# A change to a kernel

A Trainium2 kernel in raw Bass. Each change is traced through the code before it is run; then its result is given, and at the end why.

## The inputs

From the reference program:

~~~python
kernel_name = 'mk_prb_d4_jaxref_r8_74c107'
~~~

The reference program's inputs, by name, type and shape:

~~~text
L0_attn_x: float32 [16, 256, 128]
L0_attn_W_qkv: float32 [384, 128]
L0_attn_b_qkv: float32 [384]
L0_ffn_Wr: float32 [128, 8]
L0_ffn_W1: float32 [8, 128, 512]
L0_ffn_W2: float32 [8, 512, 128]
L1_attn_log_lambda_raw: float32 [128]
L1_attn_Wb: float32 [128, 128]
L1_attn_bb: float32 [128]
L1_attn_Wc: float32 [128, 128]
L1_attn_bc: float32 [128]
L1_attn_gamma: float32 [128]
L1_attn_beta: float32 [128]
L1_ffn_router_W: float32 [128, 15]
L1_ffn_router_b: float32 [15]
L1_ffn_sW1: float32 [128, 128]
L1_ffn_sb1: float32 [128]
L1_ffn_sW2: float32 [128, 128]
L1_ffn_sb2: float32 [128]
L1_ffn_eW1: float32 [15, 128, 128]
L1_ffn_eb1: float32 [15, 128]
L1_ffn_eW2: float32 [15, 128, 128]
L1_ffn_eb2: float32 [15, 128]
L2_attn_Wq: float32 [128, 128]
L2_attn_Wk: float32 [128, 128]
L2_attn_Wv: float32 [128, 128]
L2_ffn_Wr: float32 [128, 8]
L2_ffn_br: float32 [8]
L2_ffn_W1: float32 [8, 128, 512]
L2_ffn_b1: float32 [8, 512]
L2_ffn_W2: float32 [8, 512, 128]
L2_ffn_b2: float32 [8, 128]
L3_attn_W_attn: float32 [128, 384]
L3_attn_b_attn: float32 [384]
L3_attn_W_proj: float32 [128, 128]
L3_attn_b_proj: float32 [128]
L3_ffn_w_gate: int32 [384, 128]
L3_ffn_w_up: int32 [384, 128]
L3_ffn_w_down: int32 [128, 384]
~~~

## The kernel

This version passes the check below. Parts that the changes do not touch are left out, as marked.

~~~python
from contextlib import ExitStack
import numpy as np
import concourse.bass as bass
from concourse import mybir
F32 = mybir.dt.float32
F16 = mybir.dt.float16
BF16 = mybir.dt.bfloat16
I32 = mybir.dt.int32
U32 = mybir.dt.uint32
ALU = mybir.AluOpType
ACT = mybir.ActivationFunctionType
AX = mybir.AxisListType
P = 128
B = 16
T = 256
NT = B * T // P
H = 16
# ... lines 18 to 21 left out
NJ = H // NG
NPAIR = H // 2
CAP = 1280
EPS = 1e-5
# ... lines 26 to 32 stand in the diff
FF = 512
NF = FF // P
HID = 384
NHC = HID // P
SORTED = (0, 2)
RING3 = 3
IN_FLIGHT = {0: 6, 2: 3}
RING_IN = max(IN_FLIGHT.values())
BLOCKS = {l: -(-((B * T * TOPK[l] + EXPERTS[l] * (P - 1)) // P) // IN_FLIGHT[l]) * IN_FLIGHT[l]
# ... lines 42 to 57 stand in the diff
        return 0, 0
    first = BLOCKS_A_TURN[layer] * (n - BLOCK_TURNS[layer][0])
    return first, max(0, min(BLOCKS_A_TURN[layer], BLOCKS[layer] - first))
def feed_forward_plan(layer):
# ... lines 62 to 68 left out
    for k in range(nh):
        pieces.append(("H", k))
        if m < ny and k >= need[m] + 1:
            pieces.append(("Y", m))
            m += 1
    pieces += [("Y", mm) for mm in range(m, ny)]
    return pieces, nh, ny, need
RING = {"S": "S", "M": "S", "V": "S", "P": "S", "R": "S", "Z": "S", "T": "T", "Q": "T",
# ... lines 77 to 83 stand in the diff
def turn_steps(layer, n):
    here, ahead, far, behind = (0 <= m < B for m in (n, n + 1, n + 2, n - 1))
    if layer in SORTED:
        nb, pieces = blocks_of(layer, n)[1], []
        for i in range(nb + 2 if nb else 0):
            pieces += [(kind, i - lag) for lag, kind in enumerate("XHY") if 0 <= i - lag < nb]
# ... lines 90 to 95 left out
    else:
        frame = []
        for h in range(H):
# ... lines 99 to 114 left out
            if layer == 0 and n in SEARCH_TURNS and h < SEARCHES_A_TURN * SEARCH_STEPS:
                k, part = divmod(h, SEARCH_STEPS)
# ... lines 117 to 121 left out
    slots, done, placed, steps = frame.count("F"), 0, 0, []
# ... lines 123 to 132 left out
    for kind, k in steps:
        ring = RING.get(kind)
# ... lines 135 to 139 left out
class Turn:
    def __init__(self, layer, n, loop=None):
        self.layer, self.n, self.loop = layer, n, loop
        self.steps = turn_steps(layer, n)
        self.par = n % 2
    def count(self, per, plus=0):
        if self.loop is None:
            return self.n * per + plus
        return self.loop * (2 * per) + (self.n * per + plus)
# ... lines 149 to 152 left out
    def use(self, ring):
        before = sum(ring_uses(self.layer, ring, m) for m in range(-2, self.n))
        if self.loop is None:
            return before
        return self.loop * (2 * ring_uses(self.layer, ring, self.n)) + before
def run_turns(eng, layer, body, unlooped=0, behind_first=None):
    last = B if layer == 1 else B + 1
# ... lines 160 to 169 left out
def settle(eng, sem):
    eng.sem_inc(sem, 1)
class Chain:
    def __init__(self, eng, sem):
        self.eng, self.sem, self.base, self.n = eng, sem, 0, 0
# ... lines 175 to 178 left out
    def wait(self, mark):
        self.eng.wait_ge(self.sem, mark)
    def link(self, ins):
        self.wait(self.mark(ins))
class TurnChain(Chain):
    def __init__(self, eng, sem, layer):
        super().__init__(eng, sem)
        self.total, self.counts = 0, {}
        self.loop_from, self.loop_to = LOOPS[layer]
    def enter(self, turn):
        self.turn = turn
        if turn.loop is None:
            self.base = self.total
        else:
# ... lines 193 to 198 stand in the diff
            assert self.n == self.counts[self.loop_from - 1], (self.n, self.counts)
            if self.turn.n == self.loop_from + 1:
# ... lines 201 to 203 left out
def build(nc, d, out):
    ctx = ExitStack()
    with ctx:
        def sb(name, shape, dt=F32):
            return ctx.enter_context(nc.sbuf_tensor(name, shape, dt))
# ... lines 209 to 211 left out
        def sem(name):
            if name not in sems:
                sems[name] = ctx.enter_context(nc.semaphore(name))
# ... lines 215 to 224 stand in the diff
        w1, w2 = {1: sb("w1_1", [P, 16, P])}, {1: sb("w2_1", [P, 16, P])}
        b1, b2 = {1: sb("b1_1", [P, 16])}, {1: sb("b2_1", [16, P])}
# ... lines 227 to 229 left out
        slot = sb("slot", [P, 2, NT], U32)
# ... lines 231 to 234 left out
        nend = sb("nend", [P, 8])
        ebf = sb("ebf", [P, MAXBLOCKS])
# ... lines 237 to 245 stand in the diff
        bq0 = sb("bq0", [P, 4])
        bv0 = sb("bv0", [P, P])
        rope0 = sb("rope0", [P, 4, T])
        wq2 = sb("wq2", [P, 3, P])
        rope2 = sb("rope2", [P, 2, B])
# ... lines 251 to 266 left out
        ident = sb("ident", [P, P])
# ... lines 268 to 276 left out
        MV = sb("MV", [P, NT, 2])
        vare = sb("vare", [P, NT])
        rstd = sb("rstd", [P, NT])
# ... lines 280 to 318 left out
        pS = psum("pS", [P, 2, 512])
        pT_ = psum("pT_", [P, 2, 512])
        pH = psum("pH", [P, 2, 512])
        pY = psum("pY", [P, 512])
        pO = psum("pO", [P, 512])
        xin = d["x"].rearrange("(t p) e -> p t e", p=P)
        xout = out.rearrange("b (c p) e -> p (b c) e", p=P)
# ... lines 326 to 331 stand in the diff
                       (maskb[:, :, :], d["c_mask"]), (identb[:, :], d["c_identb"]), (rank[:, :, :], d["c_rank"]),
# ... lines 333 to 344 left out
        full = {k: 16 * len(v) for k, v in loads.items()}
# ... lines 346 to 348 left out
        def y_before(layer, turn, m):
            at = [local for kind, k, local in turn.steps if kind == "Y" and k == m]
            return turn.use("Y") + at[0] + 1
        def place_in(turn, i):
            l, per = turn.layer, BLOCKS_A_TURN[turn.layer]
            ring = IN_FLIGHT[l]
            first = per * (turn.n - BLOCK_TURNS[l][0]) + i
            rounds = first // ring + 1
            return first % ring, rounds if turn.loop is None else turn.loop * (2 * per // ring) + rounds
        before_in = BLOCKS[0] // IN_FLIGHT[0]
        def tokens_in(turn, rounds):
# ... lines 360 to 367 stand in the diff
            steps = turn_steps(layer, n)
            at = [step[:2] for step in steps].index(("M", 0))
            return sum(RING.get(kind) == "S" for kind, _, _ in steps[at + 1:])
        block = ctx.enter_context(nc.Block())
        @block.tensor
        def _(pe):
            pe.wait_ge(sem("ld_id"), full["ld_id"])
            def phase_a(l):
                def turned(g):
# ... lines 377 to 383 stand in the diff
                    pe.wait_ge(sem("logits_copied"), PRIMED + min(l, 3) * (NT // 4) + g - 1)
                    for u in range(4):
                        t = 4 * g + u
                        ins = pe.matmul(pT_[:, g % 2, u * 16:u * 16 + EXPERTS[l]], XT[:, t * P:(t + 1) * P],
# ... lines 388 to 394 left out
            def hidden(l, turn, k, use, s):
                pe.wait_ge(s("H_free"), PRIMED + use - (0 if l == 3 and k == 0 else 1))
# ... lines 397 to 401 left out
                ins.then_inc(s("H_full"), 1)
            def project(l, turn, m, use, local, s):
                need = plans[l][3]
                pe.wait_ge(s("H_free"), PRIMED + turn.use("H") + need[m] + 1)
                pe.wait_ge(s("Y_free"), PRIMED + use + 1 - Y_BANKS[l])
                yb = y_bank(l, local)
                if l == 1:
                    for half in range(2):
                        shared = 2 * m + half == 15
                        if shared:
                            pe.wait_ge(s("T_free"), PRIMED + turn.use("T") + 1)
# ... lines 413 to 457 left out
            def take_turn(turn):
# ... lines 459 to 462 left out
                for at, (kind, k, local) in enumerate(turn.steps):
# ... lines 464 to 470 left out
                    elif kind == "W":
                        yb = y_bank(l, local)
                        pe.wait_ge(s("Y_free"), PRIMED + use_y + local + 1 - Y_BANKS[l])
                    if kind == "H" and l in SORTED:
                        ring = k % RING3
                        place_, nth = place_in(turn, k)
                        pe.wait_ge(s("H_free"), PRIMED + use_h + max(local - 1, used_at(turn, "X", k) + 1))
                        pe.wait_ge(sem(f"w_in{place_}"), expert_in(turn, nth))
# ... lines 479 to 481 left out
                        ins.then_inc(s("H_full"), 1)
                    elif kind == "Y" and l in SORTED:
                        ring, place_ = k % RING3, place_in(turn, k)[0]
                        pe.wait_ge(s("H_free"), PRIMED + use_h + used_at(turn, "H", k) + 1)
                        pe.wait_ge(s("Y_free"), PRIMED + use_y + local)
# ... lines 487 to 492 left out
                        ins.then_inc(s("Y_full"), 1)
                    elif kind == "C":
                        first = SEARCHES_A_TURN * SEARCH_TURNS[0] - 1
                        pe.wait_ge(sem("counted"), PRIMED + turn.count(SEARCHES_A_TURN, k - first))
# ... lines 497 to 504 left out
                    elif kind == "H":
                        hidden(l, turn, k, use_h + local, s)
                    elif kind == "Y":
                        project(l, turn, k, use_y + local, local, s)
                    elif kind == "X":
# ... lines 510 to 516 stand in the diff
                            ins = pe.transpose(bank[0:16, c * P:(c + 1) * P], gst[:, par, c, :], ident[:, :])
                        ins.then_inc(s("T_full"), 1)
                    elif kind == "R":
                        pe.matmul(bank[:, 0:T], wb1[:, :], XT[:, bass.ts(turn.row(1), T)], start=True, stop=True)\
                          .then_inc(s("S_full"), 1)
                    elif kind == "Z":
                        pe.wait_ge(s("scanned"), PRIMED + turn.row(1))
                        pe.wait_ge(s("row_staged"), PRIMED + turn.row(1))
# ... lines 525 to 535 left out
                    elif kind == "V":
                        pe.wait_ge(s("row_staged"), PRIMED + turn.row(2))
# ... lines 538 to 540 left out
                    elif kind == "S":
                        if not paired:
                            pe.wait_ge(s("S_free"), PRIMED + use_s + local - 1)
                            row_scores_mask(l, bank)
                        pe.wait_ge(s(f"spread{k // 8}"), PRIMED + turn.count(16, 32))
# ... lines 546 to 549 left out
                    elif kind == "M":
                        last = max(loc for kd, kk, loc in turn.steps[:at] if kd == "S") if k == 0 else -1
                        pe.wait_ge(s("S_free"), PRIMED + use_s + last + 1)
# ... lines 553 to 597 left out
                    elif kind == "W":
                        turned = [loc for kd, kk, loc in turn.steps if kd == "Q" and kk == 1][0]
# ... lines 600 to 611 left out
                pe.wait_ge(sem("xts_ready"), PRIMED + (l + 1) * (NT // 4))
# ... lines 613 to 616 left out
                    pe.wait_ge(sem(f"L{l}_S_free"), PRIMED + ring_uses(l, "S", -2))
# ... lines 618 to 624 left out
        def _(act):
# ... lines 626 to 633 left out
                        act.wait_ge(sem("turned"), PRIMED + l * (NT // 4) + g + 1)
                        act.activation(XT[:, g * 4 * P:(g + 1) * 4 * P], pS[:, g % 2, :], ACT.Copy)\
                           .then_inc(sem("xts_ready"), 1)
# ... lines 637 to 643 left out
            def take_turn(turn):
# ... lines 645 to 647 left out
                for kind, k, local in turn.steps:
# ... lines 649 to 651 left out
                    if kind in "XH" and l in SORTED:
                        act.wait_ge(s("H_full"), PRIMED + use_h + local + 1)
                        bank = pH[:, local % 2, :]
                        ring, place_ = k % RING3, place_in(turn, k)[0]
# ... lines 656 to 664 left out
                    elif kind == "H":
# ... lines 666 to 672 left out
                        done = k - 4
# ... lines 674 to 707 left out
        def _(pool):
            chain = Chain(pool, sem("pool_chain"))
            chain.link(pool.memset(neghalf[:, :], -0.5))
            for l in range(4):
                s = lambda n: sem(f"L{l}_{n}")
                if l == 3:
                    pool.wait_ge(sem("ld_3"), full["ld_3"])
# ... lines 715 to 717 left out
                for g in range(NT // 4):
                    four = slice(4 * g, 4 * g + 4)
                    pool.wait_ge(sem("stats"), PRIMED + l * (NT // 4) + g + 1)
                    chain.link(pool.tensor_scalar(vare[:, four], MV[:, four, 1], EPS, None, ALU.add))
                    pool.tensor_tensor(rstd[:, four], vare[:, four], neghalf[:, four], ALU.pow).then_inc(sem("rstd"), 1)
                pool.wait_ge(sem("xts_ready"), PRIMED + (l + 1) * (NT // 4))
                if l == 1:
                    pool.wait_ge(sem("gates"), PRIMED + l + 1)
                if l == 1:
                    pool.wait_ge(sem("ld_1"), full["ld_1"])
                split = TurnChain(pool, sem(f"L{l}_pool_chain"), l)
                def stage(turn, par):
                    if l == 1:
                        pool.wait_ge(s("x_final"), PRIMED + turn.row())
                        settle(pool, sem("pool_settled"))
                        split.link(pool.tensor_copy(gst[:, par, :, :], GA[:, bass.ds(turn.count(2, 2), 2), :]))
                        settle(pool, sem("pool_settled"))
                        pool.tensor_tensor(xtb[:, par, :], XT[:, bass.ts(turn.row(1), T)],
                                           bc1[:, 0:1].to_broadcast([P, T]), ALU.add).then_inc(s("row_staged"), 1)
                    else:
                        pool.tensor_copy(xtb[:, par, :], XT[:, bass.ts(turn.row(1), T)]).then_inc(s("row_staged"), 1)
                def take_turn(turn):
                    split.enter(turn)
                    if 0 <= turn.n + 1 < B:
# ... lines 742 to 754 stand in the diff
                            if l == 0:
                                split.link(pool.tensor_tensor(qkf[:, 0, :], qkf[:, 0, :], qkf[:, 1, :], ALU.add))
                            halves = [0, 1]
                        both_sides = qkf[:, 0, :].rearrange("p (b t) -> p b t", b=2)
                        if halves and (turn.n < 0 or kind == "D"):
                            for half in (list(halves) if turn.n < 0 else halves[:1]):
                                if half == 0:
                                    settle(pool, sem("pool_settled"))
                                    split.link(pool.tensor_copy(qk16[:, QK_HIGH, :], both_sides))
                                else:
                                    pool.tensor_tensor(qk16[:, QK_LOW, :], both_sides, qk16[:, QK_HIGH, :],
# ... lines 766 to 774 stand in the diff
                            split.link(pool.tensor_scalar(zve[:, :], zmv[:, :, 1], EPS, None, ALU.add))
                            pool.tensor_tensor(zr[:, :], zve[:, :], neghalf[:, 0:2], ALU.pow).then_inc(s("z_rstd"), 1)
                        elif kind == "N" and l == 1:
                            wide = lambda a: a[:, None, :].to_broadcast([P, 2, P])
                            pool.wait_ge(s("z_normal"), PRIMED + turn.row(1))
                            split.link(pool.tensor_tensor(zg[:, 0, :, :], zn[:, :, :], wide(gam1), ALU.mult))
                            pool.tensor_tensor(zg[:, 1, :, :], zg[:, 0, :, :], wide(bet1), ALU.add)\
# ... lines 782 to 815 stand in the diff
            dve.memset(wb[:, :, :], 0.0).then_inc(sem("zeroed"), 1)
            chain.link(dve.memset(pO[:, :], 0.0))
            chain.link(dve.memset(va[:, :, :, :, DH:DH + 1], 1.0))
            chain.link(dve.memset(mx[:, :, :, :], 0.0))
            chain.link(dve.memset(GA[:, :, :], 0.0))
            chain.link(dve.memset(gst[:, :, :, :], 0.0))
            def phase_a(l):
# ... lines 823 to 832 stand in the diff
                n = EXPERTS[l]
                half = slice(NT // 2 * part, NT // 2 * (part + 1))
# ... lines 835 to 837 left out
                dve.wait_ge(sem("logits_copied"), PRIMED + l * (NT // 4) + NT // 8 * (part + 1))
# ... lines 839 to 842 left out
                dve.wait_ge(sem("exp_logits"), PRIMED + 2 * l + part + 1)
# ... lines 844 to 902 left out
                dve.wait_ge(sem("xn_ready"), PRIMED + (l + 1) * (NT // 4))
# ... lines 904 to 937 left out
            def search(turn, tc, k, bank, s):
                parts = search_parts(tc)
                if bank is not None:
                    searched[:] = [parts[0](bank)]
                    tc.wait(searched[0])
                    dve.sem_inc(s("S_free"), 1)
# ... lines 944 to 949 left out
            def above_capacity():
                dve.wait_ge(sem("counted"), PRIMED + SEARCH_BITS + 1)
                chain.link(dve.tensor_tensor(keep[:, :, :], key[:, :, :], e_t(thr[:, :].bitcast(F32)), ALU.is_gt))
                dve.tensor_reduce(cnt[:, :], keep[:, :, :], AX.X, ALU.add).then_inc(sem("counted"), 1)
            def cut_to_capacity(k, bank, s):
                before = wide_rb
                if k == 0:
                    chain.link(dve.tensor_scalar(left[:, :], bank[:, 0:8], -1.0, float(CAP), ALU.mult, ALU.add))
                    dve.sem_inc(s("S_free"), 1)
                    dve.tensor_tensor(cmp_[:, :, :], key[:, :, :], e_t(thr[:, :].bitcast(F32)), ALU.is_equal)\
                       .then_inc(sem("counted"), 1)
                elif k == 1:
                    dve.tensor_copy(flat(before), bank[:, 0:8 * NT]).then_inc(s("S_free"), 1)
                else:
                    before_and_total(bank)
                    dve.sem_inc(s("S_free"), 1)
# ... lines 966 to 969 left out
                    for choice in range(TOPK[0]):
                        chain.link(dve.tensor_tensor(before, oh[:, choice, :, :], keep[:, :, :], ALU.mult))
                        chain.link(dve.tensor_reduce(slotf[:, choice, :], before.rearrange("p e t -> p t e"), AX.X,
                                                     ALU.add))
                        chain.link(dve.tensor_tensor(gk[:, choice, :], gk[:, choice, :], slotf[:, choice, :],
                                                     ALU.mult))
            def combine(l, final, stats, tiles, gathered=True):
                for t in tiles:
# ... lines 978 to 988 stand in the diff
                        if gathered:
                            chain.wait(final[t - 1])
                        stats[t - 1] = chain.mark(dve.bn_stats(st6[:, (t - 1) % 4, :], X[:, t - 1, :]))
                    if t >= 2:
                        chain.wait(stats[t - 2])
                        last = chain.mark(dve.bn_aggr(MV[:, t - 2, :], st6[:, (t - 2) % 4, :]))
# ... lines 995 to 1004 stand in the diff
                c_.wait(m)
                settle(dve, sem("dve_settled"))
# ... lines 1007 to 1009 left out
                settle(dve, sem("dve_settled"))
                c_.link(dve.tensor_copy(MV[:, bass.ds(tile, 2), :], mv4[:, 0:2, :]))
            def take_turn(turn, tc):
                l, par, nxt = turn.layer, turn.par, 1 - turn.par
                s = lambda n: sem(f"L{l}_{n}")
# ... lines 1015 to 1027 left out
                def gate():
                    for k, local in ungated:
                        dve.wait_ge(s("tanh_done"), PRIMED + use_h + local + 1)
                        dve.wait_ge(s("Y_full"), PRIMED + use_y)
# ... lines 1032 to 1036 left out
                for kind, k, local in turn.steps:
# ... lines 1038 to 1042 left out
                    elif RING.get(kind) == "Y":
                        yb = y_bank(l, local)
                        dve.wait_ge(s("Y_full"), PRIMED + use_y + local + 1)
                    if kind == "P":
                        dve.wait_ge(s("qk_split"), PRIMED + turn.row(2))
                        if turn.n > -2:
                            dve.wait_ge(s("packed"), PRIMED + turn.count(48, 96))
# ... lines 1050 to 1063 left out
                        ins.then_inc(s("S_free"), 1)
                    elif kind == "V":
# ... lines 1066 to 1072 left out
                        tc.link(ins)
                        dve.sem_inc(s("S_free"), 1)
# ... lines 1075 to 1082 stand in the diff
                            dve.tensor_reduce(mx[:, 0, j, col:col + 1], bank[:, 0:P], AX.X, ALU.max)
                            ins = dve.tensor_reduce(mx[:, 1, j, col:col + 1], bank[:, P:P + T], AX.X, ALU.max)
                        else:
                            ins = dve.tensor_reduce(mx[:, :, j, col], bank.rearrange("p (c n) -> p c n", c=2),
                                                    AX.X, ALU.max)
                        ins.then_inc(s("S_free"), 1)
                        gate()
                    elif kind == "M":
                        q = stk[:, nxt if k == 0 else par, 2 * k:2 * k + 2, 0:T]
                        dve.scalar_tensor_tensor(q, bank.rearrange("p (j n) -> p j n", j=2), -1.0, q,
                                                 ALU.mult, ALU.add).then_inc(s("S_free"), 1)
# ... lines 1094 to 1098 left out
                        search(turn, tc, 0, bank, s)
                    elif kind == "c":
# ... lines 1101 to 1107 stand in the diff
                            before_x()
                            wrote_x(dve.tensor_tensor(x2, x2, both(yb[:, 0:2 * P]), ALU.add))
                        else:
                            if k == 0:
                                dve.wait_ge(s("row_staged"), PRIMED + turn.row(1))
# ... lines 1113 to 1120 left out
                        dve.sem_inc(s("Y_free"), 1)
                    elif kind == "H" and l == 3:
                        ungated.append((k, local))
                    elif kind == "R":
                        tc.link(dve.tensor_scalar(vals[:, :], bank[:, 0:T], bb1[:, 0:1], oml[:, 0:1],
                                                  ALU.add, ALU.mult))
                        dve.sem_inc(s("S_free"), 1)
                        dve.tensor_tensor_scan(hT[:, :], lamrow[:, :], vals[:, :], 0.0, ALU.mult, ALU.add)\
                           .then_inc(s("scanned"), 1)
                    elif kind == "Z":
# ... lines 1131 to 1134 left out
                        settle(dve, sem("dve_settled"))
# ... lines 1136 to 1138 left out
                        dve.sem_inc(s("z_stats"), 1)
                    elif kind == "N" and l == 1:
# ... lines 1141 to 1145 left out
                        dve.sem_inc(s("S_free"), 1)
                        dve.sem_inc(s("z_normal"), 1)
# ... lines 1148 to 1151 left out
                    elif kind == "J":
# ... lines 1153 to 1156 left out
                        dve.sem_inc(s("S_free"), 1)
                        if k == 1:
# ... lines 1159 to 1161 left out
                            dve.sem_inc(s("out_read" if l == 3 else "x_final"), 1)
                    elif kind == "W":
                        xb = X[:, bass.ds(turn.count(2, -2), 2), :]
                        tc.link(dve.tensor_tensor(xb, xb, both(yb[:, 0:2 * P]), ALU.add))
                        dve.sem_inc(s("Y_free"), 1)
                        dve.sem_inc(s("x_final"), 1)
                    elif kind == "e":
                        row_stats(tc, turn.count(2, -2))
                    elif kind == "E":
                        before_x()
# ... lines 1172 to 1177 stand in the diff
                if l == 0:
                    dve.wait_ge(sem("ld_cst"), full["ld_cst"])
                if l < 3:
                    dve.wait_ge(sem(f"ld_{l}"), full[f"ld_{l}"])
# ... lines 1182 to 1189 left out
                final, stats = {}, {}
                tc = TurnChain(dve, sem(f"L{l}_dve_chain"), l)
                run_turns(dve, l, lambda turn: take_turn(turn, tc),
                          behind_first=(lambda: routing(l)) if l in SORTED else None)
                dve.wait_ge(sem(f"L{l}_x_final"), PRIMED + B)
                if l == 1:
                    row_stats(chain, NT - 2)
                    dve.sem_inc(sem("stats"), NT // 4)
                if l in SORTED:
                    combine(l, final, stats, range(2 * (B - 2), NT + 2))
        primed = [n for n in sems if n in SHARED_SIGNALS or (n.startswith("L") and not n.endswith("_chain"))]
        @block.sync
        def _(sp):
            def load(l, ring, k):
                e = sp.value_load(eb[0:1, bass.ds(k, 1)], min_val=0, max_val=EXPERTS[l] - 1)
                sp.dma_start(wb[:, ring, :], d[f"w_{l}"][bass.ds(e, 1), :, :].rearrange("e p n -> (e p) n"))\
# ... lines 1206 to 1215 stand in the diff
                settle(sp, sem("sp_settled"))
                if turn.n > -2:
                    sp.wait_ge(s("spread0"), spread_before)
                    settle(sp, sem("sp_settled"))
                    sp.wait_ge(s("spread1"), spread_before)
# ... lines 1221 to 1245 stand in the diff
                        load(l, k, k)
            def load_inputs(groups):
                for group in groups:
                    for dst, src in loads[group]:
                        sp.dma_start(dst, src).then_inc(sem(group), 16)
            of_x = [group for group in loads if group.startswith("ld_x")]
            shared = [name for name in primed if name in SHARED_SIGNALS]
            for name in shared:
                sp.sem_inc(sem(name), PRIMED)
            load_inputs(of_x)
            for name in primed:
                if name not in shared:
# ... lines 1258 to 1268 stand in the diff
                        sp.wait_ge(sem(f"L2_spread{half}"), PRIMED + 16 * B)
                if l != 2:
                    sp.dma_start(QK[:, 3, :], d["c_fixed"][:, l // 3, :]).then_inc(sem("fixed_rows"), 16)
                    sp.wait_ge(sem("fixed_rows"), 16 * (1 + l // 3))
                run_turns(sp, l, sp_turn, 2)
            sp.wait_ge(sem("stored"), 16 * B)
def shape_constants():
    c = {}
    f = np.float32
    c["c_ident"] = np.eye(P, dtype=f)
    c["c_ones"] = np.ones((P, P), f)
# ... lines 1280 to 1285 stand in the diff
    slope = 2.0 ** (8 - np.arange(1, H + 1, dtype=f))[:, None]
    fixed[:, 0, 1, 0], fixed[:, 0, 1, 1] = slope, np.arange(T) / 256.0
    fixed[:, 1, 1, 0], fixed[:, 1, 1, 1] = np.arange(T) / 256.0, -slope
    c["c_fixed"] = fixed.reshape(P, 2, 2 * T)
    m = np.where(np.arange(P)[None, :] > np.arange(P)[:, None], -1e30, 0.0).astype(f)
# ... lines 1291 to 1356 left out
~~~

## The check

Each version is built for the chip and then run in the instruction-level simulator with its race detector on. The run must end, and the outputs must be finite and agree with the reference within bounds. A version can fail by a data race, a semaphore race, a deadlock, NaN or inf, wrong values, a read of memory that it has not written, or a refusal by the build. The simulator fills memory that was never written with NaN and refuses most reads of bytes that still belong to an earlier tile.

## Change 1, to the kernel above

~~~diff
--- before.py
+++ after.py
@@ -26,7 +26,7 @@
 PRIMED = 3
 QSCALE = float(DH) ** -0.5
 SEARCH_BITS = 30
-SHARED_SIGNALS = ("ys_out0", "ys_out1", "ys_out2", "ys_out3", "ys_out4", "ys_out5", "stats", "rstd", "xn_ready", "turned", "xts_ready",
+SHARED_SIGNALS = ("stats", "rstd", "xn_ready", "turned", "xts_ready",
                   "logits", "logits_copied", "shifted", "exp_logits", "gates", "counted", "summed")
 EXPERTS = {0: 8, 1: 15, 2: 8}
 TOPK = {0: 2, 1: 3, 2: 1}
@@ -42,16 +42,15 @@
           for l in SORTED}
 MAXBLOCKS = max(BLOCKS.values())
 ZEROED_BLOCKS = 24
-BLOCKS_A_TURN = {0: 9, 2: 3}
-BLOCK_TURNS = {0: range(3, 11), 2: range(1, 14)}
-SCATTERS = {0: {-2: 6, -1: 13, 0: 15, 1: 15, 2: 15}, 2: {-2: 16, -1: 16}}
-SEARCH_STEPS, SEARCHES_A_TURN = 5, 3
-SEARCH_TURNS = range(1, 11)
-CAPACITY_TURN = 11
-GATHER_FROM = {0: (11, 0), 2: (14, 2)}
-GATHERS_A_HEAD = {0: {11: 1, 12: 1, 13: 1, 14: 1, 15: 1}, 2: {14: 3, 15: 4}}
-COMBINE_FROM = {0: 12, 2: 15}
-GATHERS = 8
+BLOCKS_A_TURN = {0: 6, 2: 3}
+BLOCK_TURNS = {0: range(2, 14), 2: range(1, 14)}
+SCATTERS = {0: {-2: 8, -1: 18, 0: 19, 1: 19}, 2: {-2: 6, -1: 13, 0: 13}}
+SEARCH_STEPS, SEARCHES_A_TURN, MARKS_A_SEARCH = 5, 3, 6
+SEARCH_TURNS = range(2, 12)
+CAPACITY_TURN = 12
+COMBINE_FROM = (14, 6)
+HOMES_A_LOAD = 4
+HOME_LAG = 2
 WROW = 2 * FF + NF
 def blocks_of(layer, n):
     if layer not in SORTED or n not in BLOCK_TURNS[layer]:
@@ -77,7 +76,7 @@
         "H": "H", "Y": "Y", "X": "H", "C": "S", "U": "S", "G": "T", "W": "Y", "O": "O", "J": "S"}
 LAG = 3
 Y_BANKS = {0: 1, 1: 2, 2: 1, 3: 1}
-LOOPS = {0: (3, 11), 1: (2, 14), 2: (2, 14), 3: (2, 14)}
+LOOPS = {0: (2, 12), 1: (2, 14), 2: (2, 14), 3: (2, 14)}
 PROJECT_AT, VALUES_AT = 6, 8
 MAXIMA_AT = (10, 2)
 PACK_AT, SPREAD_AT = 9, (12, 15)
@@ -193,6 +192,9 @@
             per = self.counts[self.loop_from - 1]
             self.base = turn.loop * (2 * per) + self.total
         self.n = 0
+    def pad(self, n):
+        self.eng.sem_inc(self.sem, n)
+        self.n += n
     def leave(self):
         self.counts[self.turn.n] = self.n
         if self.turn.loop is not None:
@@ -215,10 +217,13 @@
             return sems[name]
         X = sb("X", [P, NT, P])
         XT = sb("XT", [P, B * T])
-        XN = sb("XN", [P, NT, P])
+        XT_tiles = XT[:, :].rearrange("p (t e) -> p t e", e=P)
+        XN = sb("XN", [P, NT, P + 1])
         wb = sb("wb", [P, RING_IN, WROW])
         wb2 = sb("wb2", [1, RING_IN, P])
-        xsb = sb("xsb", [P, RING_IN, P])
+        xsb = sb("xsb", [P, RING_IN, P + 1])
+        home = sb("home", [P, RING_IN], U32)
+        homef = sb("homef", [P, 2, NT])
         xsT = sb("xsT", [P, RING3, P])
         hbs = sb("hbs", [P, RING3, FF])
         ysb = sb("ysb", [P, RING_IN, P])
@@ -237,9 +242,9 @@
         eb = sb("eb", [P, MAXBLOCKS], I32)
         cmpb = sb("cmpb", [P, MAXBLOCKS, 8])
         blockno = sb("blockno", [P, MAXBLOCKS])
-        XS = nc.dram_tensor("sorted_x", [MAXBLOCKS * P, P], F32, kind="Internal").ap()
+        XS = {l: nc.dram_tensor(f"sorted_x{l}", [BLOCKS[l] * P, P + 1], F32, kind="Internal").ap() for l in SORTED}
         QK = nc.dram_tensor("packed_qk", [P, PARTS, 2 * T], F16, kind="Internal").ap()
-        YS = nc.dram_tensor("sorted_y", [MAXBLOCKS * P, P], F32, kind="Internal").ap()
+        YH = nc.dram_tensor("home_y", [1 + max(TOPK[l] for l in SORTED) * NT * P, P], F32, kind="Internal").ap()
         wr = {l: sb(f"wr_{l}", [P, EXPERTS[l]]) for l in EXPERTS}
         br = {1: sb("br_1", [P, 15]), 2: sb("br_2", [P, 8])}
         wq0 = sb("wq0", [P, 5, P])
@@ -326,6 +331,7 @@
         loads = {
             **{f"ld_x{c}": [(X[:, 8 * c:8 * c + 8, :], xin[:, 8 * c:8 * c + 8, :])] for c in range(4)},
             "ld_id": [(ident[:, :], d["c_ident"])],
+            "ld_home": [(homef[:, :, :], d["c_home"])],
             "ld_0": [(wr[0][:, :], d["wr0"]), (wq0[:, :, :], d["wq0"]), (bq0[:, :], d["bq0"]),
                      (bv0[:, :], d["bv0"].partition_broadcast(P))],
             "ld_cst": [(onesr[:, :], d["c_ones"][0:1, :]), (onesm[:, :], d["c_ones"]),
@@ -360,8 +366,8 @@
             return rounds * 16 + (0 if turn.layer == 0 else 16 * before_in)
         def expert_in(turn, rounds):
             return rounds * 16 if turn.layer == 0 else rounds * 32 + 16 * before_in
-        def fetched(l, t):
-            return 16 * TOPK[l] * (t // GATHERS + 1) + (0 if l == 0 else 16 * TOPK[0] * NT // GATHERS)
+        def homes_in(l):
+            return 16 * sum(TOPK[m] for m in SORTED if m <= l)
         def used_at(turn, kind, k):
             return [loc for kd, kk, loc in turn.steps if kd == kind and kk == k][0]
         def uses_behind_maxima(layer, n):
@@ -377,7 +383,7 @@
                     pe.wait_ge(sem("xn_ready"), PRIMED + l * (NT // 4) + g + 1)
                     pe.wait_ge(sem("xts_ready"), PRIMED + l * (NT // 4) + g - 1)
                     for u in range(4):
-                        ins = pe.transpose(pS[:, g % 2, u * P:(u + 1) * P], XN[:, 4 * g + u, :], ident[:, :])
+                        ins = pe.transpose(pS[:, g % 2, u * P:(u + 1) * P], XN[:, 4 * g + u, 0:P], ident[:, :])
                     ins.then_inc(sem("turned"), 1)
                 def logits(g):
                     pe.wait_ge(sem("xts_ready"), PRIMED + l * (NT // 4) + g + 1)
@@ -510,7 +516,7 @@
                         place_, nth = place_in(turn, k)
                         pe.wait_ge(s("H_free"), PRIMED + use_h + local - 1)
                         pe.wait_ge(sem(f"xs_in{place_}"), tokens_in(turn, nth))
-                        pe.transpose(pH[:, local % 2, 0:P], xsb[:, place_, :], ident[:, :]).then_inc(s("H_full"), 1)
+                        pe.transpose(pH[:, local % 2, 0:P], xsb[:, place_, 0:P], ident[:, :]).then_inc(s("H_full"), 1)
                     elif kind == "G":
                         pe.wait_ge(s("row_staged"), PRIMED + turn.row(1))
                         for c in range(2):
@@ -742,13 +748,9 @@
                         stage(turn, 1 - turn.par)
                     halves = []
                     sorts = SCATTERS[l].get(turn.n, 0) if l in SORTED and turn.loop is None else 0
-                    gathers_now = GATHERS_A_HEAD[l].get(turn.n, 0) if l in SORTED and turn.loop is None else 0
-                    if gathers_now:
-                        pool.wait_ge(s("S_free"), PRIMED + turn.use("S"))
-                        pool.wait_ge(s("row_staged"), PRIMED + min(B, turn.n + 2))
                     for kind, k, local in turn.steps:
-                        if kind == ("S" if turn.n < 0 else "D") and k < sorts and turn.n > -2:
-                            scatter(1)
+                        if kind == ("S" if turn.n < 0 else "D") and sorts and turn.n > -2:
+                            scatter(sorts * (k + 1) // H - sorts * k // H)
                         if kind == "P" and k == 1:
                             pool.wait_ge(s("S_free"), PRIMED + turn.use("S") + local + 1)
                             settle(pool, sem("pool_settled"))
@@ -766,9 +768,13 @@
                                                        ALU.subtract)\
                                         .then_inc(s("qk_split"), 1)
                                 halves = halves[1:]
-                        if kind == "D":
-                            if gathers_now and (turn.n, k) >= GATHER_FROM[l]:
-                                gather(gathers_now)
+                        if kind == "Y" and l in SORTED:
+                            place_ = place_in(turn, k)[0]
+                            pool.wait_ge(s("Y_free"), PRIMED + turn.use("Y") + local + 1)
+                            settle(pool, sem("pool_settled"))
+                            pool.indirect_dma_start(
+                                YH, bass.IndirectOffsetOnAxis(ap=home[:, place_:place_ + 1], axis=0),
+                                ysb[:, place_, :], None).then_inc(sem(f"homed{place_}"), 16)
                         elif kind == "Z":
                             pool.wait_ge(s("z_stats"), PRIMED + turn.row(1))
                             settle(pool, sem("pool_settled"))
@@ -782,34 +788,21 @@
                                 .then_inc(s("z_done"), 1)
                     if turn.n == -2 and l in SORTED:
                         if l == 0:
-                            pool.wait_ge(sem("places_zeroed"), 16 * -(-MAXBLOCKS // ZEROED_BLOCKS))
+                            pool.wait_ge(sem("places_zeroed"),
+                                         16 * sum(-(-BLOCKS[m] // ZEROED_BLOCKS) for m in SORTED))
                         pool.wait_ge(sem("places_ready"), 1 + SORTED.index(l))
                         scatter(sorts)
                     split.leave()
-                scatters = [(t, choice) for t in range(NT) for choice in range(TOPK.get(l, 0))]
+                scatters = [(t, choice) for choice in range(TOPK.get(l, 0)) for t in range(NT)]
                 def scatter(n):
                     for t, choice in scatters[:n]:
-                        pool.indirect_dma_start(XS, bass.IndirectOffsetOnAxis(ap=slot[:, choice, t:t + 1], axis=0),
+                        if choice == 1 and t == 0:
+                            pool.wait_ge(sem("sorted_out"), 16 * NT)
+                            chain.link(pool.tensor_copy(XN[:, :, P], homef[:, 1, :]))
+                        pool.indirect_dma_start(XS[l], bass.IndirectOffsetOnAxis(ap=slot[:, choice, t:t + 1], axis=0),
                                                 XN[:, t, :], None).then_inc(sem("sorted_out"), 16)
                     del scatters[:n]
-                gathers = [(t, choice) for t in range(NT) for choice in range(TOPK.get(l, 0))]
-                def gather(n):
-                    if len(gathers) == NT * TOPK[l]:
-                        for ring in range(RING_IN):
-                            n_out = sum(len(range(ring, BLOCKS[m], IN_FLIGHT[m])) for m in SORTED
-                                        if m <= l and ring < IN_FLIGHT[m])
-                            pool.wait_ge(sem(f"ys_out{ring}"), PRIMED + 16 * n_out)
-                    for t, choice in gathers[:n]:
-                        if t >= GATHERS and choice == 0:
-                            pool.wait_ge(sem(f"fetched{t % GATHERS}"), fetched(l, t - GATHERS))
-                        dst = XN[:, t, :] if choice == 0 else XT[:, t * P:(t + 1) * P]
-                        pool.indirect_dma_start(
-                            dst, None, YS, bass.IndirectOffsetOnAxis(ap=slot[:, choice, t:t + 1], axis=0))\
-                            .then_inc(sem(f"fetched{t % GATHERS}"), 16)
-                    del gathers[:n]
                 run_turns(pool, l, take_turn)
-                if l in SORTED:
-                    gather(NT * TOPK[l])
         @block.vector
         def _(dve):
             chain = Chain(dve, sem("dve_chain"))
@@ -823,10 +816,13 @@
                 s = lambda n: sem(f"L{l}_{n}")
                 if l == 0:
                     combine(l, {}, {}, range(NT + 2), gathered=False)
+                if l in SORTED:
+                    dve.wait_ge(sem("ld_home"), full["ld_home"])
+                    chain.link(dve.tensor_copy(XN[:, :, P], homef[:, 0, :]))
                 for g in range(NT // 4):
                     dve.wait_ge(sem("rstd"), PRIMED + l * (NT // 4) + g + 1)
                     for t in range(4 * g, 4 * g + 4):
-                        ins = dve.tensor_scalar(XN[:, t, :], X[:, t, :], MV[:, t, 0:1], rstd[:, t:t + 1],
+                        ins = dve.tensor_scalar(XN[:, t, 0:P], X[:, t, :], MV[:, t, 0:1], rstd[:, t:t + 1],
                                                 ALU.subtract, ALU.mult)
                     ins.then_inc(sem("xn_ready"), 1)
             def choose(l, part):
@@ -978,11 +974,11 @@
                     if t < NT and not gathered and t % 8 == 0:
                         dve.wait_ge(sem(f"ld_x{t // 8}"), 16)
                     if t < NT and gathered:
-                        dve.wait_ge(sem(f"fetched{t % GATHERS}"), fetched(l, t))
+                        dve.wait_ge(sem(f"fetched{t // HOMES_A_LOAD}"), homes_in(l))
                         for choice in range(TOPK[l]):
                             if choice:
                                 chain.wait(final[t])
-                            src = XN[:, t, :] if choice == 0 else XT[:, t * P:(t + 1) * P]
+                            src = XN[:, t, 0:P] if choice == 0 else XT[:, t * P:(t + 1) * P]
                             final[t] = chain.mark(dve.scalar_tensor_tensor(
                                 X[:, t, :], src, gk[:, choice, t:t + 1], X[:, t, :], ALU.mult, ALU.add))
                     if 1 <= t <= NT:
@@ -995,10 +991,11 @@
                         if (t - 2) % 4 == 3:
                             chain.wait(last)
                             dve.sem_inc(sem("stats"), 1)
-            def combined_at(l, n, h):
-                turns = B - COMBINE_FROM[l]
-                first, last = ((NT * (H * (n - COMBINE_FROM[l]) + hh)) // (H * turns) for hh in (h, h + 1))
-                return [t for t in range(first, last) if t < 2 * (B - 2)]
+            def combined_at(n, h):
+                in_turns = 2 * (B - 2)
+                first_n, first_h = COMBINE_FROM
+                steps, at = H * (B - first_n) - first_h, H * (n - first_n) + h - first_h
+                return range(in_turns * at // steps, in_turns * (at + 1) // steps) if at >= 0 else ()
             def row_stats(c_, tile):
                 for c in range(2):
                     m = c_.mark(dve.bn_stats(st6[:, c, :], X[:, tile + c, :]))
@@ -1075,8 +1072,8 @@
                         if k == 1:
                             dve.sem_inc(s("v_ready"), 1)
                     elif kind == "D":
-                        if l in SORTED and turn.n >= COMBINE_FROM[l]:
-                            combine(l, final, stats, combined_at(l, turn.n, k))
+                        if l in SORTED and turn.loop is None:
+                            combine(l, final, stats, combined_at(turn.n, k))
                     elif kind == "S":
                         j, col = k // NG, 32 * (k % NG) + MAXROW
                         if l == 3:
@@ -1101,7 +1098,7 @@
                         search(turn, tc, k % 10, None, s)
                     elif kind == "Y" and l in SORTED:
                         place_, nth = place_in(turn, k)
-                        dve.wait_ge(sem(f"ys_out{place_}"), PRIMED - 16 + tokens_in(turn, nth))
+                        dve.tensor_copy(home[:, place_:place_ + 1], xsb[:, place_, P:P + 1])
                         dve.tensor_copy(ysb[:, place_, :], yb[:, 0:P]).then_inc(s("Y_free"), 1)
                     elif kind == "Y":
                         if l == 3:
@@ -1172,6 +1169,8 @@
                         if l == 1:
                             dve.sem_inc(s("x_final"), 1)
                             settle(dve, sem("dve_settled"))
+                if l == 0 and turn.n == LOOPS[0][0] - 1:
+                    tc.pad(SEARCHES_A_TURN * MARKS_A_SEARCH)
                 tc.leave()
             for l in range(4):
                 phase_a(l)
@@ -1206,10 +1205,20 @@
                   .then_inc(sem(f"w_in{ring}"), 16)
                 if l == 2:
                     sp.dma_start(wb2[:, ring, :], d["b2_2"][bass.ds(e, 1), :]).then_inc(sem(f"w_in{ring}"), 16)
-                sp.dma_start(xsb[:, ring, :], XS[bass.ts(k, P), :]).then_inc(sem(f"xs_in{ring}"), 16)
-            def store(l, ring, k):
-                sp.wait_ge(sem(f"L{l}_Y_free"), PRIMED + k + 1)
-                sp.dma_start(YS[bass.ts(k, P), :], ysb[:, ring, :]).then_inc(sem(f"ys_out{ring}"), 16)
+                sp.dma_start(xsb[:, ring, :], XS[l][bass.ts(k, P), :]).then_inc(sem(f"xs_in{ring}"), 16)
+            def load_homes(l):
+                for ring in range(RING_IN):
+                    n_out = sum(len(range(ring, BLOCKS[m], IN_FLIGHT[m])) for m in SORTED
+                                if m <= l and ring < IN_FLIGHT[m])
+                    sp.wait_ge(sem(f"homed{ring}"), 16 * n_out)
+                sp.wait_ge(sem(f"L{l}_row_staged"), PRIMED + B)
+                for c in range(NT // HOMES_A_LOAD):
+                    tiles = slice(HOMES_A_LOAD * c, HOMES_A_LOAD * (c + 1))
+                    for choice in range(TOPK[l]):
+                        to = XN[:, tiles, 0:P] if choice == 0 else XT_tiles[:, tiles, :]
+                        first = 1 + (choice * NT + tiles.start) * P
+                        sp.dma_start(to, YH[first:first + HOMES_A_LOAD * P, :].rearrange("(t p) e -> p t e", p=P))\
+                          .then_inc(sem(f"fetched{c}"), 16)
             def pack(turn, s):
                 split, spread_before = PRIMED + turn.row(3), PRIMED + turn.count(16, 32)
                 sp.wait_ge(s("qk_split"), split)
@@ -1221,25 +1230,33 @@
                 for r, blocks in enumerate((slice(1, 3), slice(1, 4, 2), slice(0, 3, 2))):
                     sp.dma_start(QK[:, r, :].rearrange("p (b t) -> p b t", b=2), qk16[:, blocks, :])\
                       .then_inc(s("packed"), 16)
+            def refill(turn, k):
+                l = turn.layer
+                ring, per = IN_FLIGHT[l], BLOCKS_A_TURN[l]
+                first = per * BLOCK_TURNS[l][0]
+                if turn.loop is None and per * turn.n - first + k + ring >= BLOCKS[l]:
+                    return
+                place_, nth = place_in(turn, k)
+                sp.wait_ge(sem(f"homed{place_}"), tokens_in(turn, nth))
+                load(l, place_, turn.count(per, k + ring - first))
             def sp_turn(turn):
                 l = turn.layer
                 s = lambda n: sem(f"L{l}_{n}")
                 ring, per = IN_FLIGHT.get(l, 0), BLOCKS_A_TURN.get(l, 0)
+                if l in SORTED and turn.n == B - 2:
+                    load_homes(l)
                 for kind, k, local in turn.steps:
                     if kind == "K" and k == 0:
                         pack(turn, s)
-                    elif kind == "Y" and l in SORTED:
-                        first = per * BLOCK_TURNS[l][0]
-                        place_ = place_in(turn, k)[0]
-                        done, next_, this = (turn.count(per, k + i - first) for i in (1, ring, 0))
-                        sp.wait_ge(s("Y_full"), PRIMED + done)
-                        if turn.loop is not None or per * turn.n - first + k + ring < BLOCKS[l]:
-                            load(l, place_, next_)
-                        store(l, place_, this)
+                    elif kind == "Y" and l in SORTED and k >= HOME_LAG:
+                        refill(turn, k - HOME_LAG)
                     elif kind == "w":
                         two = bass.ds(turn.count(2, -2), 2)
                         sp.wait_ge(s("x_final"), PRIMED + turn.row())
                         sp.dma_start(xout[:, two, :], X[:, two, :]).then_inc(sem("stored"), 16)
+                nb = blocks_of(l, turn.n)[1]
+                for k in range(max(0, nb - HOME_LAG), nb):
+                    refill(turn, k)
                 if l in SORTED and turn.n == BLOCK_TURNS[l][0] - 1:
                     sp.wait_ge(sem("sorted_out"), 16 * NT * sum(TOPK[m] for m in SORTED if m <= l))
                     for k in range(ring):
@@ -1258,11 +1275,12 @@
                     sp.sem_inc(sem(name), PRIMED)
             load_inputs([group for group in loads if group not in of_x])
             sp.wait_ge(sem("zeroed"), 1)
-            for c in range(0, MAXBLOCKS, ZEROED_BLOCKS):
-                n = min(ZEROED_BLOCKS, MAXBLOCKS - c)
-                sp.dma_start(XS[c * P:(c + n) * P, :].rearrange("(t p) e -> p t e", p=P),
-                             wb[:, :, :].rearrange("p r n -> p (r n)")[:, 0:n * P].rearrange("p (t e) -> p t e", e=P))\
-                  .then_inc(sem("places_zeroed"), 16)
+            for l in SORTED:
+                for c in range(0, BLOCKS[l], ZEROED_BLOCKS):
+                    n = min(ZEROED_BLOCKS, BLOCKS[l] - c)
+                    sp.dma_start(XS[l][c * P:(c + n) * P, :].rearrange("(t p) e -> p t e", p=P),
+                                 wb[:, :, :].rearrange("p r n -> p (r n)")[:, 0:n * (P + 1)]
+                                 .rearrange("p (t e) -> p t e", e=P + 1)).then_inc(sem("places_zeroed"), 16)
             for l in (0, 2, 3):
                 if l == 3:
                     for half in range(2):
@@ -1280,6 +1298,8 @@
     c["c_tri"] = np.triu(np.ones((P, P), f), 1)
     c["c_rank"] = np.broadcast_to(16.0 - np.arange(16, dtype=f), (P, NT, 16)).copy()
     c["c_blockno"] = np.broadcast_to(np.arange(MAXBLOCKS, dtype=f), (P, MAXBLOCKS)).copy()
+    token = np.arange(NT * P, dtype=f).reshape(NT, P).T
+    c["c_home"] = np.stack([1 + token, 1 + NT * P + token], axis=1)
     c["c_bitf"] = np.full((P, 8), 2.0 ** (SEARCH_BITS - 1), f)
     fixed = np.zeros((H, DH, 2, 2, T), np.float16)
     fixed[:, MAXROW // PARTS, :, 1] = 1
~~~

### Trace

1. Hunks in order.
- Constants: `ys_out*` leave SHARED_SIGNALS; BLOCKS_A_TURN, BLOCK_TURNS, SCATTERS, search turns, COMBINE_FROM and LOOPS[0] change.
- TurnChain gains `pad`.
- Buffers: XN and xsb widen to P+1; home, homef, XS per layer and YH appear; `ld_home` loads homef.
- Counters: `fetched` is replaced by `homes_in`. PE reads slice 0:P.
- Pool: scatters are respaced, gathers removed, and a scatter from ysb to YH is added with `homed{place}`.
- DVE: the home column is written, `home` is copied, combine follows new turns, and turn 1 is padded.
- SP: `refill`, `load_homes`, zeroing per layer. Constant `c_home`.

2. Block totals. Layer 0: (8192+1016)//128 = 71, rounded up to 72 by 6; 12 turns of 6 give 72. Layer 2: (4096+1016)//128 = 39; 13 turns of 3 give 39. Layer 0 scatters: 8+18+19+19 = 64 = 32·2. Layer 2: 6+13+13 = 32. The expression `sorts*(k+1)//H - sorts*k//H` telescopes to sorts over k = 0..15. The lines that place S and D are left out, but the loops over `for h in range(H)` imply sixteen. SP waits for 1024 at the end of turn 1, and for 1536 at the end of layer 2's turn 0; both totals are issued by then.

3. Does a refill read past XS[2], now only 39·128 rows? The guard applies only with `turn.loop is None`. LOOPS[2] ends at 14, and block turn 13 would ask for block 39. SP calls `run_turns(sp, l, sp_turn, 2)`, with `unlooped=2`. Its body is left out; if two turns at the end are unrolled, turn 12 asks for 33+3..35+3 = 36..38 and turn 13 returns. The old layer 0 would have asked for block 77 of 72 under any other reading, so the name and the old numbers agree. Layer 0: turn 12 asks for 66..71, turn 13 returns.

4. Ring reuse. DVE no longer waits on `ys_out`. Can it overwrite ysb or home while the YH scatter reads them? First trip, place 0: pool scatters and raises homed0 to 16; `refill` waits `tokens_in` = 16 before loading xsb place 0; PE waits xs_in0 ≥ 32 before X; H and Y follow, then DVE. Middle trip, round 6: homed0 ≥ 96. Last layer 0 round: 12·16 = 192. Layer 2's first round gives 208, and `tokens_in` gives 16+192. One DMA per place is in flight, so no count is shared. The chain orders the overwrite.

5. The `home` copy reads xsb column P after Y_full, hence after PE's xs_in wait. Pool waits Y_free, carried by the next DVE instruction, which completes after the home copy. The copy converts F32 to U32, exact for integers up to 8192. Engines and memories are legal.

6. Home column. DVE waits ld_home and writes XN[:, :, P] under chain.link. Choice-major scatters send choice 0 with homef[:,0]. At choice 1, t 0, pool waits sorted_out ≥ 512, exactly 32 full DMAs, then rewrites the column under link before the next scatter. Layer 2 has one choice only and DVE rewrites column 0 after layer 0's fetched waits. Every column byte is written first.

7. Index range: choice 1's largest is 1+4096+4095 = 8192, and YH has 8193 rows. Padding rows of XS are zero, giving home 0, a dump row never read. Real tokens get unique rows, and every row read by `load_homes` is written.

8. Row 0 is written by several padding lanes, and by scatters of different blocks in flight together. Is this a DRAM race? The Trainium skill's DMA page says DMAs through one queue are not ordered, and with a repeated destination one writer's data stays; here nothing reads it. Unordered scatters into XS already pass, so the checker does not count the whole indirect target as overlapping; whether it compares actual rows is unknown. This remains a risk.

9. Zeroing: 24·129 = 3096 elements, inside wb's 6·1028 = 6168. DMAs: 3 for 72 blocks, 2 for 39; the pool's wait totals 80. Agreed.

10. `load_homes` at SP turn 14. Waits homed0..2 ≥ 192 (layer 0) or 192+208 = 400 (layer 2), homed3..5 ≥ 192. It then needs row_staged = PRIMED+16, issued by pool at the start of turn 14. The last Y is in turn 13, so nothing it waits on needs SP's turn 14. Does the XT write meet readers? Pool's staging of row 15 is behind its turn 13 wait for S_free of P k=1, so PE's projection of row 15 has read XT. XN readers were finished by sorted_out. Closed.

11. Fetched: tile t waits group t//4 for 32, then 48. Groups 0..7 cover 32 tiles. `combined_at`: steps = 32-6 = 26; (14,6) gives tile 0, (15,15) gives 26,27. The remainder starts at 28. Rows 14 and 15 are untouched early; tiles 26,27 come at the end of turn 15. Capacity cuts end in turn 12.

12. Search: 10 turns·3 = 30 bits. PE's wait: first = 5, turn 2 gives 6+k-5 = k+1, the old turn 1 value. The chain's loop base uses counts[1], so turn 1 lacks 3·6 = 18 marks, which `pad` adds before leave; an assert in `leave` compares counts, and six marks per search sit in left-out lines. Could the pad satisfy an older mark early? Any later mark lies above the padded total and requires every prior increment; a carried older mark is not visible. The pad is an unlinked sequencer increment, a small risk.

13. Growth in SBUF is about 0.4 KiB; semaphores roughly trade six for six. homed is neither primed nor in SHARED_SIGNALS, consistent with waits at 16·n.

14. Forecast: the counts and reuse chains close. The riskiest new access is the YH scatter, whose real rows are unique and whose ysb reuse is closed by `sp.wait_ge(sem(f"homed{place_}"), tokens_in(turn, nth))`. What remains is the repeated dump row and the pad. A pass is more likely than not, with a data race next.

Verdict before the run: it passes the check (chance of passing: 66 in 100).

### Result

The version failed with a data race.

~~~text
RaceCondition: Single-core race (core 0)
WRITE(home_y) without proper synchronization with prior op WRITE(home_y) that updates homed0 to 192, but this WRITE only waited on homed0 >= 176. Both are SDMA packets (numbered per (queue, engine) ring, over the whole run, in the order their producers registered them): prior is packets on SWDGE queue 0 (qPoolDynamic) engines 14,15 (#130 on engine 0); current is packets on SWDGE queue 0 (qPoolDynamic) engines 0,1,2,3,4,5,6,7,8,9,10,11,12,13,14,15 (#131 on engine 0): the two DMAs spray these bytes over their engines differently (or the simulator does not know which engine moves which byte of on [cut]
Prior Instruction I-10004 :  PL DMACopy out=[dt.float32@home_y_set:[[128, 8193], [1, 128]]] in=[dt.float32@ysb_set:[[768, 128], [1, 128]], dt.uint32@home_set:[[6, 128], [1, 1]], R[Pool_last_index_10002]] queue=qPoolDynamic mode=Copy oob_is_err=True cce_op=AluOpType.bypass single_packet=False ant_dge_precooked=False  update:S[homed0]+=16
Current Instruction I-10009 :  PL DMACopy out=[dt.float32@home_y_set:[[128, 8193], [1, 128]]] in=[dt.float32@ysb_set+128:[[768, 128], [1, 128]], dt.uint32@home_set+1:[[6, 128], [1, 1]], R[Pool_last_index_10007]] queue=qPoolDynamic mode=Copy oob_is_err=True cce_op=AluOpType.bypass single_packet=False ant_dge_precooked=False  update:S[homed1]+=16
~~~

## Trying a fix

Step 8 names this fault: row 0 of `home_y`, shared by padding lanes of scatters in flight. Here the `homed0` write reaching 192 and the next `homed1` write meet, ordered only by `homed0` >= 176. The message is cut. Each place and lane needs its own dump row.

~~~diff
--- before.py
+++ after.py
@@ -224,5 +224,5 @@
         xsb = sb("xsb", [P, RING_IN, P + 1])
         home = sb("home", [P, RING_IN], U32)
-        homef = sb("homef", [P, 2, NT])
+        homef = sb("homef", [P, 3, NT])
         xsT = sb("xsT", [P, RING3, P])
         hbs = sb("hbs", [P, RING3, FF])
@@ -245,5 +245,5 @@
         XS = {l: nc.dram_tensor(f"sorted_x{l}", [BLOCKS[l] * P, P + 1], F32, kind="Internal").ap() for l in SORTED}
         QK = nc.dram_tensor("packed_qk", [P, PARTS, 2 * T], F16, kind="Internal").ap()
-        YH = nc.dram_tensor("home_y", [1 + max(TOPK[l] for l in SORTED) * NT * P, P], F32, kind="Internal").ap()
+        YH = nc.dram_tensor("home_y", [(RING_IN + max(TOPK[l] for l in SORTED) * NT) * P, P], F32, kind="Internal").ap()
         wr = {l: sb(f"wr_{l}", [P, EXPERTS[l]]) for l in EXPERTS}
         br = {1: sb("br_1", [P, 15]), 2: sb("br_2", [P, 8])}
@@ -1099,5 +1099,6 @@
                     elif kind == "Y" and l in SORTED:
                         place_, nth = place_in(turn, k)
-                        dve.tensor_copy(home[:, place_:place_ + 1], xsb[:, place_, P:P + 1])
+                        dve.tensor_tensor(home[:, place_:place_ + 1], xsb[:, place_, P:P + 1],
+                                          homef[:, 2, place_:place_ + 1], ALU.max)
                         dve.tensor_copy(ysb[:, place_, :], yb[:, 0:P]).then_inc(s("Y_free"), 1)
                     elif kind == "Y":
@@ -1217,5 +1218,5 @@
                     for choice in range(TOPK[l]):
                         to = XN[:, tiles, 0:P] if choice == 0 else XT_tiles[:, tiles, :]
-                        first = 1 + (choice * NT + tiles.start) * P
+                        first = (RING_IN + choice * NT + tiles.start) * P
                         sp.dma_start(to, YH[first:first + HOMES_A_LOAD * P, :].rearrange("(t p) e -> p t e", p=P))\
                           .then_inc(sem(f"fetched{c}"), 16)
@@ -1300,5 +1301,5 @@
     c["c_blockno"] = np.broadcast_to(np.arange(MAXBLOCKS, dtype=f), (P, MAXBLOCKS)).copy()
     token = np.arange(NT * P, dtype=f).reshape(NT, P).T
-    c["c_home"] = np.stack([1 + token, 1 + NT * P + token], axis=1)
+    c["c_home"] = np.stack([RING_IN * P + token, (RING_IN + NT) * P + token, token], axis=1)
     c["c_bitf"] = np.full((P, 8), 2.0 ** (SEARCH_BITS - 1), f)
     fixed = np.zeros((H, DH, 2, 2, T), np.float16)
~~~

Real homes now run from 768 to 8959 in 8960 rows, and padding lane p of place q goes to 128q + p, below 768. Within one layer, scatters in different places share no row, and `refill` orders reuse of one place. The maximum replaces the copy, so no count moves. Risks are 128 more bytes per partition, the F32 to U32 output of `tensor_tensor`, and a hidden second race in `load_homes` or layer 2. A pass is likelier than not. Chance of passing: 76 in 100.

The patched version passed the check.

The run confirms that separate dump rows for each place and lane remove the overlap, and it shows no second fault; the patched version was not run on a chip. The patch cures the fault without adding a wait, so scatters of different places may still be in flight together. It gives up no part of the change, only 767 more rows of `home_y` and a third plane of `homef`. The message is about scatters of two places. It does not show that the lanes of one scatter also need rows of their own, so "Each place and lane needs its own dump row" asks for more than was shown.

## Why change 1 failed

The deciding rule comes from the check's message: two writes to the same bytes need an order between them, even if nobody reads those bytes. The printed part of the message names no row. That it is row 0 follows from the code, where real tokens get unique rows, and the passing patch bears it out. The Trainium skill's DMA page agrees that DMAs on one queue are not ordered. Before the change each block was stored to its own rows of `YS`, so no two stores of one layer shared a row. On a chip (not run) it would not be settled which write row 0 keeps, but `load_homes` starts at row 1, so only the checker objects.

The trace in hindsight. The verdict was wrong over the question that step 8 left open. That step named the real place, "Row 0 is written by several padding lanes, and by scatters of different blocks in flight together", but the verdict did not count it as a fault.

Its comfort was that "Unordered scatters into XS already pass". Those scatters send tokens to sorted slots meant to be distinct, so their passing says nothing about a repeated row. It fits a checker that compares the rows actually written, and under such a checker row 0 collides.

Step 4 already held the rest: a place waits only for its own previous round, so layer 0 blocks fewer than six apart need not be ordered. `BLOCKS` is sized for the worst padding, 72 blocks from 8192 + 1016 rows, so blocks with padding lanes next to each other at the tail were to be expected. The reported pair is blocks 66 and 67, the last round of places 0 and 1.

Step 7 was right that row 0 is never read, but that protects the values and not the race check.

The `pad` of step 12 stands unchanged in the patched version, which passed.

To carry over. When a scatter sends padding lanes to a shared dump row, check whether two scatters that both carry padding can be in flight together. That the row is never read does not exempt it from this race detector.
